# A change to a kernel

A Trainium2 kernel in raw Bass. Each change is traced through the code before it is run; then its result is given, and at the end why.

## The inputs

From the reference program:

~~~python
kernel_name = 'mk_decoder_postln_d1_seqx_r2_e0f250'
~~~

The reference program's inputs, by name, type and shape:

~~~text
x: float32 [8, 512, 512]
ctx_1024: float32 [8, 512, 512]
L0_attn_decay_logit: float32 [512]
L0_attn_W: float32 [512, 512]
L0_attn_b: float32 [512]
L0_attn_conv_w: float32 [512, 1, 5]
L0_attn_conv_b: float32 [512]
L0_xattn_igate_w: float32 [8, 1536]
L0_xattn_igate_b: float32 [8]
L0_xattn_fgate_w: float32 [8, 1536]
L0_xattn_fgate_b: float32 [8]
L0_xattn_ln_scale: float32 [512]
L0_ffn_r1_w: float32 [256, 518]
L0_ffn_r1_b: float32 [256]
L0_ffn_r2_w: float32 [32, 256]
L0_ffn_w_up: float32 [32, 2048, 512]
L0_ffn_w_down: float32 [32, 512, 1024]
L0_ffn_a_up: float32 [16, 256, 512]
L0_ffn_a_down: float32 [16, 512, 128]
~~~

## The kernel

This version passes the check below. Parts that the changes do not touch are left out, as marked.

~~~python
from contextlib import ExitStack
import concourse.bass as bass
from concourse import mybir
F32 = mybir.dt.float32
BF16 = mybir.dt.bfloat16
I32 = mybir.dt.int32
U32 = mybir.dt.uint32
ALU = mybir.AluOpType
ACT = mybir.ActivationFunctionType
AX = mybir.AxisListType
P = 128
NB, T, D = 8, 512, 512
C = D // P
TB = T // P
NT = NB * TB
TAPS, PAD = 5, 2
NH, DH = 8, 64
NE, NG = 32, 16
RH = D // 2
RM = RH // P
INTER, AINT = 1024, 128
J = INTER // P
CAP = int(1.25 * NB * T / NE)
CAP2 = CAP - P
NTOK = NB * T
NSTAT = 6
GATE = 40
GROW = 72
NP = NH // 2
VW = DH + 1
# ... lines 31 to 36 left out
MAXBIT = 29
class Batch:
    def __init__(self, t, off):
        self.t, self.off, self.slot = t, off, off % 2
    def __add__(self, k):
        return Batch(self.t, self.off + k)
    def __sub__(self, k):
        return Batch(self.t, self.off - k)
    def line(self, per, k=0):
        fixed = self.off * per + k
        return fixed if isinstance(self.t, int) else self.t * per + fixed
    def landed(self, dmas=1):
        fixed = 16 * dmas * (self.off // 2 + 1)
        return fixed if isinstance(self.t, int) else self.t * (8 * dmas) + fixed
class Steps:
    def __init__(self, sem, names, lead=0):
        self.sem, self.names, self.lead, self.next = sem, names, lead, 0
        self.index = {n: i for i, n in enumerate(names)}
# ... lines 55 to 58 left out
    def at(self, name, b):
        per = len(self.names)
        return self.sem, b.line(per, self.lead * per + self.index[name] + 1)
# ... lines 62 to 67 left out
    def take(self, *shape, dt=F32):
        n = 1
        for s in shape:
            n *= s
        words = n if dt != BF16 else (n + 1) // 2
        at, self.used = self.used, self.used + words + words % 2
        assert self.used <= self.size, (self.used, self.size)
        v = self.arena[:, at:at + words]
        if dt != F32:
            v = v.bitcast(dt)
        if len(shape) == 2:
            v = v.rearrange("p (a b) -> p a b", a=shape[0])
        if len(shape) == 3:
            v = v.rearrange("p (a b c) -> p a b c", a=shape[0], b=shape[1])
        return v
def run_pipeline(step):
    for n in range(NB + 2):
        step(Batch(0, n), a=n < NB, s=1 <= n <= NB, r=n >= 2, x1=n + 1 < NB, x2=n + 2 < NB)
def run_experts(eng, expert):
    expert(Batch(0, 0), True, False)
    expert(Batch(0, 1), False, False)
    with eng.Fori(0, (NE - 4) // 2) as i:
        t = i * 2
        for p in range(2):
            expert(Batch(t, 2 + p), False, False)
    expert(Batch(0, NE - 2), False, False)
    expert(Batch(0, NE - 1), False, True)
def decoder_kernel(nc, xT_d, kT_d, v_d, decay_d, WT_d, b_d, cw_d, cb_d, wi_d, wf_d, ib_d, fb_d, ln_d,
# ... lines 96 to 101 stand in the diff
            return ctx.enter_context(nc.semaphore(name))
        every = {e: [] for e in ("tensor", "vector", "scalar", "pool")}
        def steps(name, names, lead=3):
            p = Steps(sem(name), names, lead)
            every[name.split("_")[-1]].append(p)
            return p
        held = sem("held")
        def hold(eng):
            eng.sem_inc(held, 1)
# ... lines 111 to 115 left out
        keep_t = ctx.enter_context(nc.sbuf_tensor("keep", [P, 1684], F32))
        one = [ctx.enter_context(nc.psum_tensor(f"bank{i}", [P, 512], F32)) for i in range(4)]
        two = [ctx.enter_context(nc.psum_tensor(f"banks{i}", [P, 1024], F32)) for i in range(2)]
        bank = one + [t[:, k * 512:(k + 1) * 512] for t in two for k in range(2)]
        keep = Room(keep_t, 1684)
        ident = keep.take(P)
        ones = keep.take(1)
        negh = keep.take(TB)
        posh = keep.take(TB)
        sc_all = keep.take(NT // 4, 4 * NE)
        w_all = keep.take(NT, 2)
# ... lines 127 to 132 stand in the diff
        idx_s = [keep.take(2, dt=I32) for _ in range(2)]
        room = Room(arena, ROOM)
        WT = room.take(C, D)
        wgq = room.take(C, 32)
        wgk = room.take(C, 32)
        gsum = room.take(GATE)
        gpart = room.take(T)
        gbias = room.take(1)
        a_dec = room.take(C)
# ... lines 142 to 145 left out
        lns = room.take(D)
# ... lines 147 to 158 left out
        x1 = [room.take(TB, D) for _ in range(2)]
        qT = [room.take(C, T) for _ in range(2)]
        kT = [room.take(C, T) for _ in range(2)]
        qs = [room.take(INT) for _ in range(2)]
        va = [room.take(TB, NH * VW + PVN - VW) for _ in range(2)]
        Dm = [room.take(2 * T) for _ in range(2)]
        vw = room.take(TB - 1, NH, VW)
        St = room.take(TB - 1, NP, VW)
        x2 = [room.take(TB, D) for _ in range(2)]
# ... lines 168 to 173 left out
        zeros = room.take(2 * D)
        g_ab, g_rl, g_ig, g_cs, g_m, g_r = (room.take(T) for _ in range(6))
        g_m0 = room.take(T, dt=BF16)
        g_rel = room.take(TB - 1, P)
        Fr = [room.take(INT, dt=BF16) for _ in range(2)]
# ... lines 179 to 181 left out
        bfs = [room.take(T, dt=BF16) for _ in range(2)]
        gcol = [room.take(TB, NH) for _ in range(2)]
        en = [room.take(TB, NH) for _ in range(2)]
# ... lines 185 to 204 left out
        zeros = zeros[:, 0:D]
# ... lines 206 to 214 left out
        Wb = bank[0:2]
        Tb = bank[2]
        Bb = bank[3]
# ... lines 218 to 228 left out
        cs_p = steps("const_pool", ["ident0", "ident"] + [f"sel{q}" for q in range(4)] +
                     [f"selF{q}" for q in range(4)] + ["up0", "up", "identh", "gsum0"] +
                     [f"gs{c}{k}" for c in range(C) for k in range(2)] + ["iota"], 0)
        re_a = steps("ret_scalar", [x for c in range(C) for x in (f"u{c}", f"cv{c}")])
        re_v = steps("ret_vector", [x for c in range(C) for x in
                                    [f"scan{c}"] + [f"tap{k}_{c}" for k in range(TAPS - 1)]])
# ... lines 235 to 240 left out
        ga_t = steps("gate_tensor", ["gates_k", "parts", "gates", "cols"])
# ... lines 242 to 265 left out
        b0 = Batch(0, 0)
        bl = Batch(0, NB - 1)
        xc = xT[:, :, PAD:PAD + T]
        room2 = Room(arena, ROOM)
        wu = [room2.take(C, 2 * INTER) for _ in range(2)]
        wd = [room2.take(J, D) for _ in range(2)]
        au = [room2.take(C, 2 * AINT) for _ in range(2)]
        ad = [room2.take(D) for _ in range(2)]
# ... lines 274 to 290 left out
        emp = room2.take(2 * NE)
        off = room2.take(1)
        slot = room2.take(2, NT)
        shi = room2.take(2, NT)
        slo = room2.take(2, NT)
        tid = room2.take(NT)
        iota_h = room2.take(2 * NE)
        iota_l = room2.take(P)
        iota_s = room2.take(2 * NE)
        LG = 8
# ... lines 301 to 319 stand in the diff
        ld_wd = [sem(f"ld_wdown{i}") for i in range(2)]
        ld_au = [sem(f"ld_aup{i}") for i in range(2)]
        ld_ad = [sem(f"ld_adown{i}") for i in range(2)]
        ld_g = [sem(f"gathered{i}") for i in range(2)]
        st_y = sem("scattered")
        NSEL = MAXBIT + 1
        se_v = steps("sel_vector", ["scT0", "scT1", "thr", "upper"] +
                     [x for i in range(NSEL) for x in (f"cmp{i}", f"bit{i}", f"thr{i}")] +
                     ["gt", "need", "off", "eqthr", "eq", "eqscan", "eqoff", "eqok", "eqsel", "sel", "scan",
                      "selbase", "masked", "posT0", "posT1", "oh0", "pr0", "s0", "oh1", "pr1", "s1",
                      "hi", "lo_", "hi2"], 0)
        se_p = steps("sel_pool", ["blk0", "blk1", "low1", "blk2", "blk3", "low2", "blk4", "blk5", "low3", "blk6",
                                  "blk7", "iotas"], 0)
        se_t = steps("sel_tensor", ["scT0", "scT1"] + [f"cnt{i}" for i in range(NSEL)] +
# ... lines 334 to 347 stand in the diff
        is_p = steps("scatterindex_pool", ["copy"])
        ld_f = [sem(f"ld_fin{i}") for i in range(NB)]
        st_f = sem("st_fin")
        fb_v = steps("finstats_vector", ["bn", "aggr"], 2)
        fi_v = steps("fin_vector", ["out"], 2)
        fi_p = steps("fin_pool", ["eps", "rstd"], 2)
        NCONST = 14
        block = ctx.enter_context(nc.Block())
        @block.sync
        def _(sp):
            for done in st_x2 + st_acc:
                sp.sem_inc(done, 16)
            def load_x(b):
                sp.wait_ge(*re_v.at(f"tap{TAPS - 2}_{C - 1}", b - 1))
                sp.dma_start(xc, xT_d[b.line(1)]).then_inc(ld_x, 16)
            def load_context(b):
                sp.wait_ge(*pv_t.at(f"pv{NP - 1}", b - 2))
                sp.dma_start(kT[b.slot], kT_d[b.line(1)]).then_inc(ld_k[b.slot], 16)
                for tb in range(TB):
                    dst = va[b.slot][:, tb, 0:NH * VW].rearrange("p (h w) -> p h w", h=NH)[:, :, 0:DH]
                    sp.dma_start(dst, v_d[b.line(1), :, tb]).then_inc(ld_v[b.slot], 16)
            def store_x2(b):
                sp.wait_ge(*n3_a.at(f"out{TB - 1}", b))
                for rows, done in ((x2_d, st_x2), (acc_d, st_acc)):
                    dst = rows[0:NTOK].rearrange("(n a p) d -> n p a d", a=TB, p=P)[b.line(1)]
                    sp.dma_start(dst, x2[b.slot]).then_inc(done[b.slot], 16)
            def step(n, a, s, r, x1, x2):
# ... lines 375 to 380 left out
            for dst, src in ((a_dec, decay_d), (cw, cw_d), (cb, cb_d), (rb, b_d)):
                sp.dma_start(dst, src).then_inc(ld_first, 16)
            load_x(b0)
            sp.dma_start(WT, WT_d).then_inc(ld_c, 16)
            sp.wait_ge(*cs_v.at("misc", b0))
            for dst, src in ((wgq[:, :, 0:NH], wi_d[:, 0:C]), (wgk[:, :, 0:NH], wi_d[:, C:2 * C]),
                             (wgv[:, :, 0:NH], wi_d[:, 2 * C:]), (wgq[:, :, NH:2 * NH], wf_d[:, 0:C]),
                             (wgk[:, :, NH:2 * NH], wf_d[:, C:2 * C]), (wgv[:, :, NH:2 * NH], wf_d[:, 2 * C:]),
                             (gbias[0:NH], ib_d), (gbias[32:GATE], fb_d), (lns, ln_d.to_broadcast([P, D])),
                             (r1x, r1x_d), (r1s[0:NSTAT], r1s_d), (r1b, r1b_d), (r2, r2_d)):
                sp.dma_start(dst, src).then_inc(ld_c, 16)
            for rows in (x2_d, acc_d):
                sp.dma_start(rows[NTOK:NTOK + P], zeros).then_inc(st_dum, 16)
                sp.dma_start(rows[NTOK + P:], zeros[0:CAP2]).then_inc(st_dum, 16)
            load_x(b0 + 1)
            sp.wait_ge(*cs_v.at("misc", b0))
            run_pipeline(step)
            sp.wait_ge(*so_v.at("save", bl))
            sp.wait_ge(*ro_t.at("lg", bl))
            for done in st_x2 + st_acc:
                sp.wait_ge(done, 16 * NB // 2 + 16)
            def load_expert(e, pair):
                s = e.slot
                sp.wait_ge(*up_t.at(f"up{J - 1}", e - 2))
# ... lines 405 to 411 stand in the diff
                load_expert(Batch(0, p), 0)
            with sp.Fori(0, NE // 2 - 1) as i:
                t, pair = i * 2, i + 1
                for p in range(2):
                    load_expert(Batch(t, 2 + p), pair)
            sp.wait_ge(st_y, 32 * NE)
            for b in range(NB):
                src = acc_d[0:NTOK].rearrange("(n a p) d -> n p a d", a=TB, p=P)[b]
                sp.dma_start(fin[b], src).then_inc(ld_f[b], 16)
            for b in range(NB):
                sp.wait_ge(*fi_v.at("out", Batch(0, b)))
                sp.dma_start(out_d[b].rearrange("(a p) d -> p a d", p=P), fin[b]).then_inc(st_f, 16)
            sp.wait_ge(st_f, 16 * NB)
        @block.tensor
        def _(pe):
# ... lines 427 to 430 left out
            def broadcast_max(b, h):
# ... lines 432 to 439 left out
                pe.matmul(Bb[:, :], identh, upper_h.rearrange("p a t -> p (a t)"), start=True, stop=False)
                pe.matmul(Bb[:, :], sel[:, h, :], bfs[b.slot], start=False, stop=True).then_inc(bc_t(f"bc{h}"), 1)
            def broadcast_decay(b, j):
# ... lines 443 to 448 left out
                pe.matmul(Bb[:, 0:INT], selF[0:GROW, j, :], Fr[b.slot][0:GROW, :], start=True, stop=True)\
                    .then_inc(fb_t(f"f{j}"), 1)
            def retention(b, tb):
                pe.wait_ge(*re_v.at(f"tap{TAPS - 2}_{C - 1}", b))
# ... lines 453 to 459 left out
                rows = slice(tb * P, (tb + 1) * P)
                for c in range(C):
                    pe.matmul(w[:, :], ST[:, c, rows], WT[:, c, :], start=(c == 0), stop=False)
                for c in range(C):
                    m = pe.matmul(w[:, c * P:(c + 1) * P], cv[:, c, rows], ident, start=False, stop=(c == C - 1))
                m.then_inc(re_t(f"w{tb}"), 1)
            def queries(b, tiles):
                for tb in tiles:
# ... lines 468 to 471 left out
                    for c in range(C):
                        m = pe.transpose(w[:, c * P:(c + 1) * P], x1[b.slot][:, tb, c * P:(c + 1) * P], ident)
# ... lines 474 to 491 left out
            def gate_columns(b):
# ... lines 493 to 495 left out
                for tb in range(TB):
                    m = pe.transpose(Tb[:, tb * GROW:(tb + 1) * GROW], gm[0:GROW, tb * P:(tb + 1) * P],
                                     ident[0:GROW, 0:GROW])
                m.then_inc(ga_t("cols"), 1)
            def state(b):
# ... lines 501 to 508 left out
                for q in range(TB - 1):
# ... lines 510 to 512 left out
                    for h in range(NH):
                        half = slice(h % 2 * DH, h % 2 * DH + DH)
# ... lines 515 to 517 left out
            def scores(b, j):
# ... lines 519 to 522 left out
                for tb in range(TB):
                    rows = slice(tb * P, (tb + 1) * P)
                    for r in range(2):
                        half = slice(r * DH, (r + 1) * DH)
                        m = pe.matmul(Sp[:, r * T + tb * P:r * T + (tb + 1) * P], kT[b.slot][half, j, rows],
                                      qT[b.slot][half, j, rows], start=True, stop=True)
                m.then_inc(at_t(f"s{j}"), 1)
            def values(b, j):
# ... lines 531 to 547 left out
                for q in range(TB - 1):
                    for r in range(2):
                        half = slice(r * DH, (r + 1) * DH)
# ... lines 551 to 554 left out
            def router_in(b, before, tiles):
                for tb in tiles:
# ... lines 557 to 566 left out
                    for c in range(C):
                        m = pe.transpose(w[:, c * P:(c + 1) * P], x2[b.slot][:, tb, c * P:(c + 1) * P], ident)
                    m.then_inc(ro_t(f"x{tb}"), 1)
            def router_stats(b, before):
# ... lines 571 to 577 left out
                for tb in range(TB):
                    m = pe.transpose(Tb[0:NSTAT, tb * P:(tb + 1) * P], st6[:, tb, :], ident)
# ... lines 580 to 596 left out
            def step(n, a, s, r, x1, x2):
# ... lines 598 to 663 left out
            for half in range(2):
                for k in range(4):
                    m = pe.transpose(Wb[half][:, k * P:(k + 1) * P], sc_all[:, half * 4 + k, :], ident)
# ... lines 667 to 671 left out
            last = slice(P - 1, P)
# ... lines 673 to 675 left out
                pe.matmul(Tb[:, 0:1], w, col, start=True, stop=True).then_inc(se_t(name), 1)
            pe.wait_ge(*se_v.at("masked", b0))
            for half in range(2):
                for k in range(4):
                    m = pe.transpose(Wb[half][:, k * P:(k + 1) * P], pos[:, half * 4 + k, :], ident)
                m.then_inc(se_t(f"posT{half}"), 1)
            for i in range(2 * NT // LG):
                pe.wait_ge(*li_v.at(f"t{i}", b0))
                for j in range(LG):
# ... lines 685 to 699 stand in the diff
                    pe.wait_ge(ld_wu[e.slot], e.landed())
                    pe.wait_ge(*xr_a.at("x1", e))
                if j == J:
                    pe.wait_ge(ld_au[e.slot], e.landed())
                if j < 2:
                    pe.wait_ge(*up_v.at(f"mul{J - 1 + j}", e - 1))
                else:
                    pe.wait_ge(*up_v.at(f"mul{j - 2}", e))
                u = Ub[(e.slot * (J + 1) + j) % 2]
                for g in range(2):
                    for c in range(C):
                        w = wu[e.slot][:, c, g * INTER + j * P:g * INTER + (j + 1) * P] if j < J else \
                            au[e.slot][:, c, g * AINT:(g + 1) * AINT]
                        m = pe.matmul(u[:, g * CAP:(g + 1) * CAP], w, xeT[:, c, :], start=(c == 0), stop=(c == C - 1))
                m.then_inc(up_t(f"up{j}"), 1)
            def down(e):
                pe.wait_ge(ld_wd[e.slot], e.landed())
# ... lines 717 to 751 stand in the diff
            act.wait_ge(ld_first, 64)
            act.activation(a_dec, a_dec, ACT.Exp, scale=-1.0).then_inc(cs_a("dec"), 1)
            act.wait_ge(*cs_v.at("tap", b0))
            def inputs(b, c):
                if c == 0:
                    act.wait_ge(ld_x, b.line(16, 16))
                    act.wait_ge(*re_t.at(f"w{TB - 1}", b - 1))
                act.activation(ST[:, c, :], xc[:, c, :], ACT.Identity, scale=a_one[:, c:c + 1])\
                    .then_inc(re_a(f"u{c}"), 1)
                act.activation(cv[:, c, :], xc[:, c, :], ACT.Identity, scale=cw[:, c, PAD:PAD + 1],
                               bias=cb[:, c:c + 1]).then_inc(re_a(f"cv{c}"), 1)
            def raw_rows(b, tb):
# ... lines 764 to 766 left out
                act.activation(raw[:, tb, :], Wb[tb % 2][:, :], ACT.Copy).then_inc(n1_a(f"raw{tb}"), 1)
            def norm1_out(b):
                act.wait_ge(*n1_p.at("shift", b))
                act.wait_ge(*l2_v.at("sum", b - 2))
                for tb in range(TB):
                    act.activation(x1[b.slot][:, tb, :], raw[:, tb, :], ACT.Identity, scale=rs1[:, tb:tb + 1],
# ... lines 773 to 787 left out
            def queries(b):
                act.wait_ge(*qs_v.at(f"qs{NP - 1}", b - 2))
                for tb in range(TB):
                    act.wait_ge(*qt_t.at(f"t{tb}", b))
                    act.activation(qT[b.slot][:, :, tb * P:(tb + 1) * P],
                                   Wb[tb % 2][:, :].rearrange("p (c t) -> p c t", c=C), ACT.Copy)\
                        .then_inc(qt_a(f"q{tb}"), 1)
            def gates_0(b):
                act.wait_ge(*ga_t.at("parts", b))
                act.activation(gpart, Tb[:, :], ACT.Copy).then_inc(ga_a("parts"), 1)
# ... lines 798 to 808 left out
            def gates_3(b):
# ... lines 810 to 812 left out
                act.activation(bfs[b.slot][0:NH], g_m[0:NH], ACT.Copy, scale=-1.0).then_inc(ga_a("hi"), 1)
            def gates_4(b):
                act.wait_ge(*ga_v.at("r1", b))
                act.activation(g_m0[0:NH], g_r[0:NH], ACT.Copy).then_inc(ga_a("m0"), 1)
                act.activation(bfs[b.slot][32:GATE], g_r[0:NH], ACT.Copy).then_inc(ga_a("mid"), 1)
            def gates_f(b):
# ... lines 819 to 822 left out
                act.activation(Fr[b.slot][0:NH], Ff[0:NH], ACT.Copy).then_inc(ga_a("Fhi"), 1)
            def gates_g(b):
                act.wait_ge(*ga_v.at("Fr", b))
                act.activation(Fm[0:NH], g_r[0:NH, 0:INT], ACT.Copy).then_inc(ga_a("Fm"), 1)
                act.activation(Fr[b.slot][32:GATE], g_r[0:NH, 0:INT], ACT.Copy).then_inc(ga_a("Fmid"), 1)
            def gates_5(b):
                act.wait_ge(*ga_t.at("cols", b))
# ... lines 830 to 832 left out
                cols = Tb[:, 0:TB * GROW].rearrange("p (a g) -> p a g", a=TB)
                act.activation(gcol[b.slot], cols[:, :, 0:NH], ACT.Copy).then_inc(ga_a("gcol"), 1)
                act.activation(en[b.slot], cols[:, :, 32:32 + NH], ACT.Exp).then_inc(ga_a("en"), 1)
                act.activation(wcol, cols[:, :, 64:64 + NH], ACT.Exp).then_inc(ga_a("w"), 1)
            def decays(b, h):
# ... lines 838 to 845 left out
                for tb in range(TB):
                    m = act.activation(d[:, tb * P:(tb + 1) * P], Bb[:, tb * P:(tb + 1) * P], ACT.Exp,
                                       bias=gcol[b.slot][:, tb, h:h + 1])
                m.then_inc(at_a(f"exp{h}"), 1)
            def first_state(b):
                act.wait_ge(*st_t.at("p0", b))
                act.activation(St[:, 0].rearrange("p j w -> p (j w)"), Wb[0][:, 0:SW], ACT.Copy).then_inc(st_a("S0"), 1)
            def router_1(b, before):
# ... lines 854 to 856 left out
                for tb in range(TB):
                    act.wait_ge(*ro_t.at(f"x{tb}", b))
                    act.activation(x2T[:, :, tb * P:(tb + 1) * P],
                                   Wb[tb % 2][:, :].rearrange("p (c t) -> p c t", c=C), ACT.Copy)\
                        .then_inc(ro_a(f"x{tb}"), 1)
            def router_stats(b):
                act.wait_ge(*ro_t.at("st", b))
                act.activation(stT[0:NSTAT], Tb[0:NSTAT, :], ACT.Copy).then_inc(ro_a("st"), 1)
# ... lines 865 to 868 left out
            def router_3(b):
                act.wait_ge(*ro_t.at("lg", b))
                act.wait_ge(*ro_v.at("lsub", b - 1))
                act.activation(lg, Wb[0][:, 0:TB * NE].rearrange("p (a e) -> p a e", a=TB), ACT.Copy)\
# ... lines 873 to 876 left out
            def step(n, a, s, r, x1, x2):
# ... lines 878 to 906 left out
                if x1:
# ... lines 908 to 910 left out
                if x1:
# ... lines 912 to 916 left out
                if x1:
# ... lines 918 to 928 left out
                if x1:
# ... lines 930 to 933 left out
                    decays(n, 0)
                    decays(n, 1)
                    first_state(n)
                if r:
                    router_4(n - 2)
            for c in range(C):
                inputs(b0, c)
            act.wait_ge(ld_c, 16 * NCONST)
# ... lines 942 to 952 stand in the diff
                    if j >= 2:
                        act.wait_ge(*up_v.at(f"mul{j - 2}", e))
                    else:
                        act.wait_ge(*up_v.at(f"mul{J - 1 + j}", e - 1))
                    k = (e.slot * (J + 1) + j) % 2
# ... lines 958 to 969 stand in the diff
        def _(dve):
            start(dve, "vector")
            for t in (xT[:, :, 0:PAD], xT[:, :, PAD + T:], wgq, wgk, wgv, gm, Fr[0], Fr[1], stT, r1s, bfs[0], bfs[1], zeros):
                dve.memset(t, 0.0)
            for t in va:
                dve.memset(t[:, :, NH * VW:], 0.0)
                dve.memset(t[:, :, 0:NH * VW].rearrange("p a (h w) -> p a h w", h=NH)[:, :, :, DH:VW], 1.0)
            dve.memset(negh, -0.5)
# ... lines 978 to 981 left out
            dve.tensor_scalar(a_dec, a_dec, 1.0, None, ALU.add).then_inc(cs_v("dec1"), 1)
# ... lines 983 to 985 left out
            dve.tensor_scalar(a_one, a_dec, -1.0, 1.0, ALU.mult, ALU.add)
            dve.tensor_tensor(cb, cb, rb, ALU.add)
            dve.tensor_scalar(cw[:, :, PAD:PAD + 1], cw[:, :, PAD:PAD + 1], 1.0, None, ALU.add).then_inc(cs_v("tap"), 1)
            dve.wait_ge(*cs_v.at("tap", b0))
            def retained(b, c):
                dve.wait_ge(*re_a.at(f"u{c}", b))
                dve.tensor_tensor_scan(ST[:, c, :], a_dec[:, c:c + 1].to_broadcast([P, T]), ST[:, c, :], 0.0,
                                       ALU.mult, ALU.add).then_inc(re_v(f"scan{c}"), 1)
                dve.wait_ge(*re_a.at(f"cv{c}", b))
                for i, k in enumerate(k for k in range(TAPS) if k != PAD):
                    if i:
                        dve.wait_ge(*re_v.at(f"tap{i - 1}_{c}", b))
                    dve.scalar_tensor_tensor(cv[:, c, :], xT[:, c, k:k + T], cw[:, c, k:k + 1], cv[:, c, :],
                                             ALU.mult, ALU.add).then_inc(re_v(f"tap{i}_{c}"), 1)
# ... lines 1000 to 1015 left out
            def scale_queries(b, j):
# ... lines 1017 to 1021 left out
                dve.tensor_tensor(qs[j % 2], qT[b.slot][:, j, P:T], Bb[:, 0:INT], ALU.mult).then_inc(qs_v(f"qs{j}"), 1)
            def weigh_values(b):
# ... lines 1024 to 1026 left out
                src = va[b.slot][:, 0:TB - 1, 0:NH * VW].rearrange("p a (h w) -> p a h w", h=NH)
                dve.tensor_tensor(vw, src, wcol[:, 0:TB - 1].unsqueeze(3).to_broadcast([P, TB - 1, NH, VW]), ALU.mult)\
                    .then_inc(st_v("vw"), 1)
            def later_states(b):
                for q in (1, 2):
# ... lines 1032 to 1041 left out
                    dve.tensor_tensor(St[:, q], St[:, q], new, ALU.add).then_inc(st_v(f"S{q}"), 1)
            def head_out(b, j):
# ... lines 1044 to 1061 left out
                dve.tensor_scalar(den, den, CELL_EPS, None, ALU.add).then_inc(ev_v(f"eps{j}"), 1)
# ... lines 1063 to 1082 left out
            def norm3_sum(b):
# ... lines 1084 to 1086 left out
                for tb in range(TB):
                    m = dve.scalar_tensor_tensor(x2[b.slot][:, tb, :], x2[b.slot][:, tb, :], rs2[:, tb:tb + 1], x1[b.slot][:, tb, :],
                                                 ALU.mult, ALU.add)
# ... lines 1090 to 1099 left out
            def gates_2(b):
# ... lines 1101 to 1103 left out
                dve.tensor_tensor_scan(g_cs[0:NH], g_rl[0:NH], g_ab[0:NH], 0.0, ALU.add, ALU.add).then_inc(ga_v("cum"), 1)
                dve.wait_ge(*ga_v.at("cum", b))
                dve.wait_ge(*ga_t.at("cols", b - 1))
                dve.tensor_tensor(gm[0:NH], g_ig[0:NH], g_cs[0:NH], ALU.add).then_inc(ga_v("g"), 1)
# ... lines 1108 to 1145 left out
            def router_stats(b):
# ... lines 1147 to 1149 left out
                dve.scalar_tensor_tensor(rt, rsum, 1.0 / (D * (D - 1.0)), rsum, ALU.mult, ALU.mult).then_inc(ro_v("msq"), 1)
                dve.wait_ge(*ro_v.at("msq", b))
                dve.scalar_tensor_tensor(rvar, rsq, 1.0 / (D - 1.0), rt, ALU.mult, ALU.subtract).then_inc(ro_v("var"), 1)
                dve.tensor_scalar(st6[:, :, 0], rsum, 1.0 / D, None, ALU.mult)
                dve.wait_ge(*ro_v.at("cnt", b))
                dve.tensor_scalar(st6[:, :, 5], nz, 1.0 / D, None, ALU.mult).then_inc(ro_v("stats"), 1)
# ... lines 1156 to 1162 left out
            def softmax_2(b):
                dve.wait_ge(*ro_a.at("exp", b))
                dve.tensor_reduce(wsum, pr, AX.X, ALU.add).then_inc(so_v("lsum"), 1)
# ... lines 1166 to 1171 left out
            def top_two(b):
# ... lines 1173 to 1179 left out
                dve.tensor_tensor(wsum, top8[:, :, 0], top8[:, :, 1], ALU.add).then_inc(so_v("sum2"), 1)
# ... lines 1181 to 1191 left out
                dve.tensor_tensor(oh0, oh0, oh1, ALU.add).then_inc(so_v("ohs"), 1)
                dve.wait_ge(*so_v.at("ohs", b))
                pair = (b - b.slot).line(NE // 2)
                dve.tensor_tensor(sc_all[:, b.slot * TB:(b.slot + 1) * TB, bass.ds(pair, NE)], oh0, pr, ALU.mult)\
# ... lines 1196 to 1198 left out
            def step(n, a, s, r, x1, x2):
# ... lines 1200 to 1234 left out
                if x1:
# ... lines 1236 to 1244 left out
                if x1:
# ... lines 1246 to 1250 left out
                if x1:
# ... lines 1252 to 1254 left out
                if x1:
# ... lines 1256 to 1264 left out
            for c in range(C):
                retained(b0, c)
                if c == 0:
                    dve.wait_ge(ld_c, 16 * NCONST)
                    dve.tensor_scalar(nbias[32:GATE], gbias[32:GATE], -1.0, None, ALU.mult)
                    dve.tensor_tensor(wgk, wgk, wgv, ALU.add).then_inc(cs_v("gkv"), 1)
            run_pipeline(step)
            dve.wait_ge(*so_v.at("save", bl))
            dve.wait_ge(*se_p.at("iotas", b0))
            for half in range(2):
# ... lines 1275 to 1280 stand in the diff
            dve.tensor_copy(scH, upper).then_inc(se_v("upper"), 1)
            dve.wait_ge(*se_v.at("upper", b0))
            thf = thr.bitcast(F32)
            for i in range(NSEL):
                src, out = (scH, cmpH) if MAXBIT - i >= 16 else (scT, cmpb)
                dve.tensor_scalar(out, src, thf, None, ALU.is_ge, ALU.add, accum_out=cnt).then_inc(se_v(f"cmp{i}"), 1)
                dve.wait_ge(*se_t.at(f"cnt{i}", b0))
                dve.tensor_scalar(bit, Tb[:, 0:1], float(CAP), float(1 << (MAXBIT - i)), ALU.is_lt, ALU.mult)\
# ... lines 1289 to 1294 left out
            dve.tensor_scalar(gt, scT, thf, None, ALU.is_gt, ALU.add, accum_out=cnt).then_inc(se_v("gt"), 1)
            dve.wait_ge(*se_t.at("gtc", b0))
            dve.tensor_scalar(need, Tb[:, 0:1], -1.0, float(CAP), ALU.mult, ALU.add).then_inc(se_v("need"), 1)
            dve.tensor_scalar(off, thf, 0.0, 2.0, ALU.is_equal, ALU.mult).then_inc(se_v("off"), 1)
            dve.wait_ge(*se_v.at("off", b0))
            dve.tensor_tensor(off, off, thf, ALU.add).then_inc(se_v("eqthr"), 1)
# ... lines 1301 to 1306 left out
            dve.tensor_tensor_scan(flat(cmpb), one_row, flat(eq), 0.0, ALU.mult, ALU.add).then_inc(se_v("eqscan"), 1)
# ... lines 1308 to 1310 left out
            dve.tensor_scalar(cmpb, cmpb, base, need, ALU.add, ALU.is_le).then_inc(se_v("eqok"), 1)
# ... lines 1312 to 1314 left out
            dve.tensor_tensor(gt, gt, cmpb, ALU.add).then_inc(se_v("sel"), 1)
            dve.wait_ge(*se_v.at("sel", b0))
            dve.tensor_tensor_scan(flat(pos), one_row, flat(gt), 0.0, ALU.mult, ALU.add).then_inc(se_v("scan"), 1)
# ... lines 1318 to 1320 left out
            dve.scalar_tensor_tensor(pos, pos, base, gt, ALU.add, ALU.mult).then_inc(se_v("masked"), 1)
# ... lines 1322 to 1327 left out
            for k in range(2):
# ... lines 1329 to 1335 left out
                dve.tensor_reduce(slot[:, k, :], ohk, AX.X, ALU.add).then_inc(se_v(f"s{k}"), 1)
            dve.wait_ge(*se_v.at("s1", b0))
            dve.tensor_scalar(shi, slot, float(P), None, ALU.is_gt).then_inc(se_v("hi"), 1)
            dve.wait_ge(*se_v.at("hi", b0))
            dve.scalar_tensor_tensor(slo, shi, -float(P), slot, ALU.mult, ALU.add).then_inc(se_v("lo_"), 1)
            dve.scalar_tensor_tensor(shi, e_all.rearrange("p t k -> p k t"), 2.0, shi, ALU.mult, ALU.add)\
                .then_inc(se_v("hi2"), 1)
            dve.wait_ge(*se_v.at("hi2", b0))
            for i in range(2 * NT // LG):
                k, tiles = i * LG // NT, slice(i * LG % NT, i * LG % NT + LG)
# ... lines 1346 to 1357 left out
                dve.tensor_tensor(hh[:, :, 0, :], hh[:, :, 0, :],
                                  tid[:, tiles].unsqueeze(2).to_broadcast([P, LG, 2 * NE]), ALU.mult)\
                    .then_inc(li_v(f"t{i}"), 1)
            dve.wait_ge(*li_t.at(f"m{2 * NT // LG - 1}", b0))
            dve.tensor_copy(tid_l, Tb[:, 0:2 * NE]).then_inc(lf_v("tid"), 1)
            dve.tensor_copy(w_l, Tb[:, 2 * NE:4 * NE]).then_inc(lf_v("w"), 1)
            dve.wait_ge(*lf_v.at("tid", b0))
            dve.tensor_scalar(emp, tid_l, 0.0, None, ALU.is_equal).then_inc(lf_v("empty"), 1)
# ... lines 1366 to 1384 stand in the diff
                    if j < J:
                        dve.tensor_tensor(hact[:, j, :], sg[k], u, ALU.mult).then_inc(up_v(f"mul{j}"), 1)
                    else:
                        dve.scalar_tensor_tensor(hact[:, j, :], sg[k], A_SCALE, u, ALU.mult, ALU.mult)\
                            .then_inc(up_v(f"mul{j}"), 1)
                    if j == 1 and not first:
                        rows_out(e - 1)
            run_experts(dve, expert)
            rows_out(Batch(0, NE - 1))
            for i in range(NB + 1):
                if i < NB:
                    b, p = Batch(0, i), i % 2
# ... lines 1397 to 1405 left out
                if i:
                    b, p = Batch(0, i - 1), (i - 1) % 2
# ... lines 1408 to 1413 left out
        def _(pool):
            start(pool, "pool")
            def select(ap, pattern, base_, mult, op, fill, done):
                pool.affine_select(out=ap, in_=ap, pattern=pattern, compare_op=op, fill=fill, base=base_,
                                   channel_multiplier=mult).then_inc(done, 1)
            pool.memset(ident, 0.0).then_inc(cs_p("ident0"), 1)
            pool.wait_ge(*cs_p.at("ident0", b0))
            select(ident, [[-1, P]], 0, 1, ALU.not_equal, 1.0, cs_p("ident"))
# ... lines 1422 to 1434 left out
            select(upper_h, [[0, TB], [1, P]], 0, -1, ALU.is_ge, MASKED, cs_p("up"))
            pool.tensor_copy(identh, ident).then_inc(cs_p("identh"), 1)
# ... lines 1437 to 1446 left out
            def power(var, rs, eps, done_eps, wait_eps, done):
                pool.tensor_scalar(rs, var, eps, None, ALU.add).then_inc(done_eps, 1)
                pool.wait_ge(*wait_eps)
                pool.tensor_tensor(rs, rs, negh, ALU.pow).then_inc(done, 1)
            def affine(mv, rs, nb, done, b, tail):
                pool.tensor_scalar(rs, mv[:, :, 1], LN_EPS, None, ALU.add).then_inc(done("eps" + tail), 1)
# ... lines 1453 to 1464 left out
            def gate_chunks(b):
                pool.wait_ge(*ga_v.at("max", b))
                pool.wait_ge(*ga_t.at("cols", b - 1))
# ... lines 1468 to 1477 left out
            def step(n, a, s, r, x1, x2):
# ... lines 1479 to 1486 left out
                    pool.wait_ge(*n1_a.at(f"out{TB - 1}", n - 1))
                    affine(mv1, rs1, nb1, n1_p, n, "")
                if r:
                    roots(n - 2)
                if a:
                    gate_chunks(n)
            run_pipeline(step)
            pool.wait_ge(*so_v.at("save", bl))
            pool.wait_ge(*ro_t.at("lg", bl))
            for done in st_x2 + st_acc:
                pool.wait_ge(done, 16 * NB // 2 + 16)
            pool.memset(blk, 0.0)
            pool.memset(low, 0.0).then_inc(se_p("blk0"), 1)
            for i, d in enumerate((0, -1, 1, -2, 2, -3, 3)):
                pool.wait_ge(*se_p.at(f"blk{i}", b0))
                if d < 0:
                    select(low, [[-1, P]], -32 * d, 1, ALU.not_equal, 1.0, se_p(f"low{-d}"))
                select(blk, [[-1, P]], -32 * d, 1, ALU.not_equal, 1.0, se_p(f"blk{i + 1}"))
            pool.iota(iota_l, pattern=[[1, P]], base=1, channel_multiplier=0, allow_small_or_imprecise_dtypes=True)
            pool.iota(iota_h, pattern=[[1, 2 * NE]], base=0, channel_multiplier=0, allow_small_or_imprecise_dtypes=True)
            pool.iota(tid, pattern=[[P, NT]], base=1, channel_multiplier=1, allow_small_or_imprecise_dtypes=True)
            pool.iota(iota_s.rearrange("p (e k) -> p e k", k=2), pattern=[[0, NE], [P, 2]], base=NTOK + 1,
                      channel_multiplier=1, allow_small_or_imprecise_dtypes=True).then_inc(se_p("iotas"), 1)
            def columns(e, ix, done):
                pool.tensor_copy(ix[e.slot], idx_l.rearrange("p (e k) -> p e k", k=2)[:, e.line(1)]).then_inc(done, 1)
            def gather(e):
                pool.wait_ge(*xr_t.at("x1", e - 2))
# ... lines 1514 to 1522 stand in the diff
                    pool.wait_ge(st_y, e.line(32))
                columns(e, idx_s, is_p("copy"))
# ... lines 1525 to 1534 stand in the diff
            gather(b0)
            gather(b0 + 1)
            for p in range(2):
                scatter(Batch(0, p))
                gather(Batch(0, 2 + p))
            with pool.Fori(0, (NE - 4) // 2) as i:
                t = i * 2
                for p in range(2):
                    scatter(Batch(t, 2 + p))
                    gather(Batch(t, 4 + p))
            for p in range(2):
                scatter(Batch(0, NE - 2 + p))
            for i in range(NB):
                b, p = Batch(0, i), i % 2
# ... lines 1549 to 1551 left out
def kernel(**inputs):
# ... lines 1553 to 1561 left out
    arrays = {
# ... lines 1563 to 1575 left out
        "r1x": chunks(g["ffn_r1_w"][:, :D].T),
        "r1s": g["ffn_r1_w"][:, D:].T,
# ... lines 1578 to 1590 left out
    out = nc.dram_tensor("out", (NB, T, D), F32, kind="ExternalOutput")
# ... lines 1592 to 1594 left out
~~~

## The check

Each version is built for the chip and then run in the instruction-level simulator with its race detector on. The run must end, and the outputs must be finite and agree with the reference within bounds. A version can fail by a data race, a semaphore race, a deadlock, NaN or inf, wrong values, a read of memory that it has not written, or a refusal by the build. The simulator fills memory that was never written with NaN and refuses most reads of bytes that still belong to an earlier tile. The race detector takes semaphore waits and drains, with what follows from them, as order. Queue order serves between TensorE's matmuls and transposes, except in the row-tile case below; on another engine it does not order a compute instruction's write after an earlier compute instruction's read, whatever the distance. It also counts as data races, when nothing orders them, two engines on one PSUM bank and 32-partition quadrant, reads included; two matmuls from different row tiles of one tiling mode into one bank and quadrant; and two Pool instructions in which different Q7 cores both read or both write the same 16 partitions, the cores being counted from each operand's start partition. A wait on an engine's compute instruction covers its earlier compute instructions. Most reads of SBUF or PSUM bytes last written under another tensor's name are refused, padding included.

## Change 1, to the kernel above

~~~diff
--- before.py
+++ after.py
@@ -96,6 +96,7 @@
                    r1x_d, r1s_d, r1b_d, r2_d, wup_d, wdn_d, aup_d, adn_d, out_d):
     x2_d = nc.dram_tensor("x2_rows", (NTOK + CAP, D), F32, kind="Internal").ap()
     acc_d = nc.dram_tensor("acc_rows", (NTOK + CAP, D), F32, kind="Internal").ap()
+    x2_q, acc_q = (t.rearrange("n (g d) -> (n g) d", g=C) for t in (x2_d, acc_d))
     ctx = ExitStack()
     with ctx:
         def sem(name):
@@ -127,6 +128,7 @@
         e_all = keep.take(NT, 2)
         tid_l = keep.take(2 * NE)
         w_l = keep.take(2 * NE)
+        quarter = keep.take(1)
         idx_l = keep.take(2 * NE, dt=I32)
         iota_e = keep.take(NE)
         idx_g = [keep.take(2, dt=I32) for _ in range(2)]
@@ -301,19 +303,17 @@
         Lh = [room2.take(LG, P) for _ in range(2)]
         Hh = [room2.take(LG, 2, 2 * NE) for _ in range(2)]
         room3 = Room(arena, ROOM, late)
-        xg = [room3.take(2, D) for _ in range(2)]
+        xg = [room3.take(D + P) for _ in range(2)]
         xeT = room3.take(C, CAP)
         sg = [room3.take(CAP) for _ in range(2)]
         hact = room3.take(J + 1, CAP)
-        yT = room3.take(C, CAP)
-        yy = [room3.take(2, D) for _ in range(2)]
+        yy = [room3.take(D + P) for _ in range(2)]
         room4 = Room(arena, ROOM)
         fin = [room4.take(TB, D) for _ in range(NB)]
         ln_st = [room4.take(TB, 6) for _ in range(2)]
         ln_mv = [room4.take(TB, 2) for _ in range(2)]
         ln_rs = [room4.take(TB) for _ in range(2)]
         Ub = bank[0:2]
-        Db = bank[2:4]
         Xb = bank[4:6]
         Yb = bank[6:8]
         ld_wu = [sem(f"ld_wup{i}") for i in range(2)]
@@ -334,14 +334,13 @@
                      ["gtc", "eqo", "selo", "posT0", "posT1"], 0)
         li_v = steps("list_vector", [f"{x}{i}" for i in range(2 * NT // LG) for x in ("oh", "w", "t")], 0)
         li_t = steps("list_tensor", [f"m{i}" for i in range(2 * NT // LG)], 0)
-        lf_v = steps("listfin_vector", ["tid", "w", "empty", "fill", "idx"], 0)
+        lf_v = steps("listfin_vector", ["tid", "w", "empty", "fill", "rows", "spread_w", "idx"], 0)
+        lf_t = steps("listfin_tensor", ["spread"], 0)
         up_t = steps("up_tensor", [f"up{j}" for j in range(J + 1)], 2)
         up_a = steps("up_scalar", [f"silu{j}" for j in range(J + 1)], 2)
         up_v = steps("up_vector", [f"mul{j}" for j in range(J + 1)], 2)
         xr_t = steps("rowsin_tensor", ["x0", "x1"], 2)
         xr_a = steps("rowsin_scalar", ["x0", "x1"], 2)
-        dn_t = steps("down_tensor", ["d0", "d1"], 2)
-        dn_a = steps("down_scalar", ["d0", "d1"], 2)
         yr_t = steps("rowsout_tensor", ["y0", "y1"], 2)
         yr_v = steps("rowsout_vector", ["y0", "y1"], 2)
         ig_p = steps("gatherindex_pool", ["copy"])
@@ -405,7 +404,7 @@
                 sp.dma_start(wu[s], wup_d[e.line(1)]).then_inc(ld_wu[s], 16)
                 sp.wait_ge(*up_t.at(f"up{J}", e - 2))
                 sp.dma_start(au[s], aup_d[pair]).then_inc(ld_au[s], 16)
-                sp.wait_ge(*dn_t.at("d1", e - 2))
+                sp.wait_ge(*yr_t.at("y1", e - 2))
                 sp.dma_start(wd[s], wdn_d[e.line(1)]).then_inc(ld_wd[s], 16)
                 sp.dma_start(ad[s], adn_d[pair]).then_inc(ld_ad[s], 16)
             for p in range(2):
@@ -685,15 +684,20 @@
                     m = pe.matmul(Tb[:, 0:4 * NE], Lh[i % 2][:, j], Hh[i % 2][:, j].rearrange("p a b -> p (a b)"),
                                   start=(i + j == 0), stop=(i * LG + j == 2 * NT - 1))
                 m.then_inc(li_t(f"m{i}"), 1)
+            pe.wait_ge(*lf_v.at("rows", b0))
+            for k, src in enumerate((tid_l, w_l)):
+                rest = src.rearrange("p (e k) -> p e k", k=2)[0:CAP2, :, 1]
+                for c in range(C):
+                    m = pe.matmul(Bb[CAP2 * c:CAP2 * (c + 1), k * NE:(k + 1) * NE], ident[0:CAP2, 0:CAP2], rest,
+                                  start=True, stop=True)
+            m.then_inc(lf_t("spread"), 1)
             def rows_in(e):
                 pe.wait_ge(ld_g[e.slot], e.landed(2))
                 for k in range(2):
                     pe.wait_ge(*xr_a.at(f"x{k}", e - 1))
-                    for c in range(2):
-                        ch = slice((2 * k + c) * P, (2 * k + c + 1) * P)
-                        pe.transpose(Xb[k][:, c * CAP:c * CAP + P], xg[e.slot][:, 0, ch], ident)
-                        m = pe.transpose(Xb[k][:, c * CAP + P:(c + 1) * CAP], xg[e.slot][0:CAP2, 1, ch],
-                                         ident[0:CAP2, 0:CAP2])
+                    for c in range(C * k, C + k):
+                        at = c % C * P
+                        m = pe.transpose(Xb[k][:, at:at + P], xg[e.slot][:, c * P:(c + 1) * P], ident)
                     m.then_inc(xr_t(f"x{k}"), 1)
             def up(e, j):
                 if j == 0:
@@ -717,35 +721,24 @@
                 pe.wait_ge(ld_ad[e.slot], e.landed())
                 pe.wait_ge(*up_v.at(f"mul{J}", e))
                 for k in range(2):
-                    pe.wait_ge(*dn_a.at(f"d{k}", e - 1))
-                    for c in range(2):
-                        ch = slice((2 * k + c) * P, (2 * k + c + 1) * P)
-                        for j in range(J + 1):
-                            w = wd[e.slot][:, j, ch] if j < J else ad[e.slot][:, ch]
-                            m = pe.matmul(Db[k][:, c * CAP:(c + 1) * CAP], w, hact[:, j, :], start=(j == 0), stop=(j == J))
-                    m.then_inc(dn_t(f"d{k}"), 1)
-            def rows_out(e):
-                pe.wait_ge(*dn_a.at("d1", e))
-                for k in range(2):
                     pe.wait_ge(*yr_v.at(f"y{k}", e - 1))
-                    for c in range(C):
+                    for j in range(J + 1):
+                        w = wd[e.slot][:, j, :] if j < J else ad[e.slot]
                         if k == 0:
-                            m = pe.transpose(Yb[0][:, c * P:(c + 1) * P], yT[:, c, 0:P], ident)
+                            m = pe.matmul(Yb[0][:, :], hact[:, j, 0:P], w, start=(j == 0), stop=(j == J))
                         else:
-                            m = pe.transpose(Yb[1][0:CAP2, c * P:(c + 1) * P], yT[:, c, P:CAP], ident)
+                            for c in range(C):
+                                m = pe.matmul(Yb[1][CAP2 * c:CAP2 * (c + 1), 0:P], hact[:, j, P:CAP],
+                                              w[:, c * P:(c + 1) * P], start=(j == 0), stop=(j == J))
                     m.then_inc(yr_t(f"y{k}"), 1)
             def expert(e, first, last_):
-                up(e, 0)
-                if not first:
-                    rows_out(e - 1)
-                for j in range(1, J + 1):
+                for j in range(J + 1):
                     up(e, j)
                 if not last_:
                     rows_in(e + 1)
                 down(e)
             rows_in(b0)
             run_experts(pe, expert)
-            rows_out(Batch(0, NE - 1))
         @block.scalar
         def _(act):
             start(act, "scalar")
@@ -942,11 +935,12 @@
             run_pipeline(step)
             def rows_in(e):
                 act.wait_ge(*up_t.at(f"up{J}", e - 1))
-                for k in range(2):
-                    act.wait_ge(*xr_t.at(f"x{k}", e))
-                    act.activation(xeT[:, 2 * k:2 * k + 2, :],
-                                   Xb[k][:, 0:2 * CAP].rearrange("p (c t) -> p c t", c=2), ACT.Copy)\
-                        .then_inc(xr_a(f"x{k}"), 1)
+                act.wait_ge(*xr_t.at("x0", e))
+                act.activation(xeT[:, :, 0:P], Xb[0][:, :].rearrange("p (c t) -> p c t", c=C), ACT.Copy)\
+                    .then_inc(xr_a("x0"), 1)
+                act.wait_ge(*xr_t.at("x1", e))
+                act.activation(xeT[:, :, P:CAP], Xb[1][:, 0:P].rearrange("p (c t) -> p c t", c=C), ACT.Copy)\
+                    .then_inc(xr_a("x1"), 1)
             def expert(e, first, last):
                 for j in range(J + 1):
                     act.wait_ge(*up_t.at(f"up{j}", e))
@@ -958,12 +952,6 @@
                     act.activation(sg[k], Ub[k][:, 0:CAP], ACT.Silu).then_inc(up_a(f"silu{j}"), 1)
                 if not last:
                     rows_in(e + 1)
-                act.wait_ge(*yr_t.at("y1", e - 1))
-                for k in range(2):
-                    act.wait_ge(*dn_t.at(f"d{k}", e))
-                    act.activation(yT[:, 2 * k:2 * k + 2, :],
-                                   Db[k][:, 0:2 * CAP].rearrange("p (c t) -> p c t", c=2), ACT.Copy)\
-                        .then_inc(dn_a(f"d{k}"), 1)
             rows_in(b0)
             run_experts(act, expert)
         @block.vector
@@ -1275,6 +1263,8 @@
                 dve.wait_ge(*se_t.at(f"scT{half}", b0))
                 dve.tensor_copy(scT[:, half * 4:half * 4 + 4, :], Wb[half][:, :].rearrange("p (k t) -> p k t", k=4))\
                     .then_inc(se_v(f"scT{half}"), 1)
+            for c in range(C):
+                dve.memset(quarter[CAP2 * c:CAP2 * (c + 1)], float(c))
             dve.memset(thr, 1 << MAXBIT).then_inc(se_v("thr"), 1)
             dve.wait_ge(*se_v.at("scT1", b0))
             upper = scT.rearrange("p a b -> p (a b)").bitcast(BF16).rearrange("p (n k) -> p n k", k=2)[:, :, 1]
@@ -1366,19 +1356,25 @@
             dve.wait_ge(*lf_v.at("empty", b0))
             dve.tensor_tensor(emp, emp, iota_s, ALU.mult).then_inc(lf_v("fill"), 1)
             dve.wait_ge(*lf_v.at("fill", b0))
-            dve.scalar_tensor_tensor(idx_l, tid_l, -1.0, emp, ALU.add, ALU.add).then_inc(lf_v("idx"), 1)
+            dve.scalar_tensor_tensor(tid_l, tid_l, -1.0, emp, ALU.add, ALU.add).then_inc(lf_v("rows"), 1)
+            dve.wait_ge(*lf_v.at("rows", b0))
+            dve.tensor_copy(idx_l, tid_l)
+            dve.wait_ge(*lf_t.at("spread", b0))
+            dve.tensor_copy(w_l.rearrange("p (e k) -> p e k", k=2)[:, :, 1], Bb[:, NE:2 * NE]).then_inc(lf_v("spread_w"), 1)
+            dve.wait_ge(*lf_v.at("spread_w", b0))
+            dve.tensor_scalar(idx_l.rearrange("p (e k) -> p e k", k=2)[:, :, 1], Bb[:, 0:NE], float(C), quarter,
+                              ALU.mult, ALU.add).then_inc(lf_v("idx"), 1)
             def rows_out(e):
                 dve.wait_ge(*is_p.at("copy", e - 1))
                 w = w_l.rearrange("p (e k) -> p e k", k=2)[:, e.line(1)]
                 dve.wait_ge(*yr_t.at("y0", e))
-                dve.tensor_scalar(yy[e.slot][:, 0, :], Yb[0][:, :], w[:, 0:1], None, ALU.mult).then_inc(yr_v("y0"), 1)
+                dve.tensor_scalar(yy[e.slot][:, 0:D], Yb[0][:, :], w[:, 0:1], None, ALU.mult).then_inc(yr_v("y0"), 1)
                 dve.wait_ge(*yr_t.at("y1", e))
-                dve.tensor_scalar(yy[e.slot][0:CAP2, 1, :], Yb[1][0:CAP2, :], w[0:CAP2, 1:2], None, ALU.mult)\
-                    .then_inc(yr_v("y1"), 1)
+                dve.tensor_scalar(yy[e.slot][:, D:], Yb[1][:, 0:P], w[:, 1:2], None, ALU.mult).then_inc(yr_v("y1"), 1)
             def expert(e, first, last):
                 for j in range(J + 1):
                     if j == 0:
-                        dve.wait_ge(*dn_t.at("d1", e - 1))
+                        dve.wait_ge(*yr_t.at("y1", e - 1))
                     k = (e.slot * (J + 1) + j) % 2
                     dve.wait_ge(*up_a.at(f"silu{j}", e))
                     u = Ub[k][:, CAP:2 * CAP]
@@ -1514,9 +1510,9 @@
                 columns(e, idx_g, ig_p("copy"))
                 pool.wait_ge(*ig_p.at("copy", e))
                 hold(pool)
-                for k, n in enumerate((P, CAP2)):
-                    pool.indirect_dma_start(out=xg[e.slot][0:n, k, :], out_offset=None, in_=x2_d,
-                                            in_offset=bass.IndirectOffsetOnAxis(ap=idx_g[e.slot][0:n, k:k + 1], axis=0))\
+                for k, (cols, rows) in enumerate(((slice(0, D), x2_d), (slice(D, D + P), x2_q))):
+                    pool.indirect_dma_start(out=xg[e.slot][:, cols], out_offset=None, in_=rows,
+                                            in_offset=bass.IndirectOffsetOnAxis(ap=idx_g[e.slot][:, k:k + 1], axis=0))\
                         .then_inc(ld_g[e.slot], 16)
             def scatter(e):
                 if e.off:
@@ -1525,10 +1521,10 @@
                 pool.wait_ge(*is_p.at("copy", e))
                 pool.wait_ge(*yr_v.at("y1", e))
                 hold(pool)
-                for k, n in enumerate((P, CAP2)):
-                    pool.indirect_dma_start(out=acc_d,
-                                            out_offset=bass.IndirectOffsetOnAxis(ap=idx_s[e.slot][0:n, k:k + 1], axis=0),
-                                            in_=yy[e.slot][0:n, k, :], in_offset=None, compute_op=ALU.add)\
+                for k, (cols, rows) in enumerate(((slice(0, D), acc_d), (slice(D, D + P), acc_q))):
+                    pool.indirect_dma_start(out=rows,
+                                            out_offset=bass.IndirectOffsetOnAxis(ap=idx_s[e.slot][:, k:k + 1], axis=0),
+                                            in_=yy[e.slot][:, cols], in_offset=None, compute_op=ALU.add)\
                         .then_inc(st_y, 16)
             pool.wait_ge(*lf_v.at("idx", b0))
             pool.wait_ge(st_dum, 64)
~~~

### Trace

1. The diff in order.
- `x2_q, acc_q`: quarter-row views `[(NTOK+CAP)*4, 128]` of the two DRAM tensors.
- `quarter`: new one-word column in `keep`.
- room3: `xg` and `yy` become D+P = 640 words per slot. `yT` and `Db` (banks 2,3) go.
- Steps: `lf_v` gains `rows`, `spread_w`; `lf_t` is new; `dn_t`, `dn_a` go.
- SP: the `wd` load waits on `yr_t y1`.
- PE: spread matmuls into `Bb` (bank 3); `rows_in` uses five transposes into banks 4,5; `down` writes banks 6,7 directly; `rows_out` goes.
- ACT: `rows_in` is reshaped and the yT copies go.
- DVE: `quarter` memsets, the index and weight spread, `rows_out`, and the hact wait.
- Pool: both gathers and scatters span 128 partitions; the second uses the quarter views.

2. Constants: CAP = int(1.25*4096/32) = 160, CAP2 = 32, C = 4, so `CAP2 * c` is 0, 32, 64, 96. Every new partition slice is one quadrant, and the Trainium skill's TensorE page allows output starts at exactly these partitions.

3. View `"n (g d) -> (n g) d"`: row n, quarter g is view row 4n+g, of 128 words. The largest index should be 4*4255+3 = 17023. The view has 4256*4 = 17024 rows. Empty slots: tid 0 gives 0-1+iota_s, with iota_s = 4097+p+128k; k=1, p=31 gives 4255. In bounds, because only p<32 of k=1 is spread.

4. Does `keep` still fit? Printed takes: ident 128, ones 2, negh 4, posh 4, sc_all 1024, w_all 64, e_all 64, tid_l 64, w_l 64, idx_l 64, iota_e 32, idx_g 4, idx_s 4 = 1522 words. With `quarter` (1 padded to 2) that is 1524 of 1684, i.e. 6096 of 6736 bytes, leaving 640 bytes. Any further `keep.take` stands in left-out lines, so the printed sum closes but the full total cannot be formed. room3 shrinks: xg and yy each lose 2*384 words and yT loses 640.

5. room3's later buffers move down. Could xeT, hact or yy now land on bytes still in use for selection? The value of `late` is left out. Pool waits `lf_v idx` before any gather. PE waits `ld_g` before its transposes, ACT waits `xr_t`, and up, silu and mul follow. So every first room3 write comes after `idx`, whose wait covers all earlier DVE work; PE list reads precede `m{last}`, which DVE waits for. The selection buffers are dead by then.

6. `quarter`: four DVE memsets under its own name, before the `thr` increment. The reader is DVE `tensor_scalar(... float(C), quarter ...)`. Between them, `wait_ge(*se_v.at("upper"))` covers the memsets. An immediate with a `[P,1]` pointer is a legal scalar pair, and the one tensor input is PSUM.

7. Spread, PE side. PE waits `rows`, the fifth lf_v increment, which covers `w_l` (second) and the in-place rewrite of tid_l. `matmul(Bb[32c:32c+32, k*32:(k+1)*32], ident[0:32,0:32], rest)` has K=32, M=32, N=32, always row tile 0, column tile c. For k=1, `start=True` clears the bits that k=0 set in that quadrant. Does that lose the indices? The PSUM page says only bits are cleared, not data, and nothing accumulates afterwards. All 128 partitions × 64 columns are written. Earlier Bb readers (ACT exp, DVE scaling) finish within the pipeline whose results DVE needs before `save`; PE's wait on `rows` comes after that.

8. Spread, DVE side. `tensor_copy(idx_l, tid_l)` follows the `rows` wait. PE and DVE both only read tid_l then. DVE waits `spread`, so its write to w_l k=1 follows PE's read. The `spread_w` wait covers the earlier idx_l copy, so overwriting idx_l k=1 is ordered write after write. Both DVE reads of bank 3 follow the last PE matmul there; later PE code uses banks 0,1,4,5,6,7. Pool's wait on `idx` covers the copy of the k=0 columns. Increment order rows, spread_w, idx matches the name list. The integers stay below 2^24, so converting to int32 is exact.

9. Gather e: DMA 0 fills xg[:,0:512] with rows 0–127 of the expert. DMA 1 puts quarter g of row 128+r at partition 32g+r, columns 512:640. Both have 128 partitions and `ld_g` gains 32, matching `landed(2)` = 32*(off//2+1): 32 for e=0, 64 for e=2. xg reuse waits `xr_t x1` of e-2, which follows the fifth transpose.

10. `rows_in`: k=0 gives c=0..3 at 0,128,256,384 in bank 4; k=1 gives range(4,5), `at` = 4%4*128 = 0, source columns 512:640. Xb[1][f, 32g+r] is feature 128g+f of row 128+r. ACT reads it as (c t), c=4, t=32, into xeT[:, g, 128+r]. That is the layout the up matmuls want. Bank 4 reuse waits xr_a x0 of e-1, bank 5 x1 of e-1. ACT's overwrite of xeT waits `up8` of e-1.

11. `down`: Yb[0] gets hact[:,j,0:128]ᵀ times wd[:,j,:], shape [128,512], one full bank, nine terms. Yb[1]: four groups open together in bank 7, each at 32c. Is a group's partial sum lost to another's start? The PSUM page's zero region is bank × written quadrants, and each group owns a quadrant. The row tile is the same for all (K=128). Partition 32c+r holds quarter c of row 128+r, matching idx and w spread. For j=8, `ad[e.slot]` is [P,512], sliced likewise.

12. Reuse without dn. hact: DVE's j=0 waits `yr_t y1` of e-1, after down(e-1)'s last read. wd and ad: SP waits y1 of e-2. Lead check: yr_t starts from 2*2 = 4; at("y1", -2) = -4+4+2 = 2 and at("y1", -1) = 4 both pass; for e=0 the value is 6, reached after two real increments. ACT's removed waits protected only yT and Db. `sg` is guarded by the retained mul waits.

13. Deadlock? Middle trip e=5. PE up(5,0) needs mul7(4), done in DVE expert 4. DVE j=0 needs y1(4), from down(4), already earlier in PE order. down(4) needs mul8(4) and yr_v y(3), which DVE did at j=1 of expert 4. DVE j=1 of expert 5 then runs rows_out(4). Pool scatter(4) follows, then gather(6), needed by rows_in(6) at the end of PE expert 5. ACT gives silu before rows_in(6). No edge returns. First trip: DVE skips rows_out, and gathers 0 and 1 precede any scatter. Last: PE skips rows_in, DVE's final rows_out(31) waits y1(31), scatter(31) follows, and st_y reaches 32*32 as SP expects.

14. `rows_out`: yy[:,0:512] and yy[:,512:640] are both written on all 128 partitions from fully written PSUM. yy slot reuse rests on is_p copy e-1, which follows `st_y >= 32(e-1)`, thus scatter e-2 landed. PE's down(e+1) waits yr_v of e before overwriting banks 6 and 7.

15. Accumulating scatter: does one DMA repeat a destination? The indices 4*row+c differ for every (r,c). Its partner writes whole rows of other tokens or dummy rows 4096..4223, against 4224..4255. Distinctness comes from the selection giving a token one slot per expert. Successive experts are separated by the full st_y count. The DMA page's warnings on duplicates and overlapping accumulates are respected.

16. End: `fin` overlays the arena after st_y 1024, which implies y1(31), down(31) and the last silu. Nothing from the expert phase remains.

17. No fault follows from the printed lines. The riskiest new access is the DVE overwrite of `w_l` and `idx_l` k=1 around PE's spread reads; `dve.wait_ge(*lf_t.at("spread", b0))` and the `spread_w` wait close it. What remains open is hidden takes in `keep` and builder details of the quarter view. The forecast is a pass.

Verdict before the run: it passes the check (chance of passing: 86 in 100).

### Result

The version passed the check. It also gave the right result on a Trainium2 chip.

## Why change 1 passed

A near version failed with a data race:

~~~text
RaceCondition: Serialization hazard (Pool instruction with Q7 core 0 writing SBUF partitions 32-47 then Pool instruction with Q7 core 2 writing SBUF partitions 32-47): the earlier instruction is Pool instruction #150 and engine Pool is only synchronized with Pool instructions through #148 when the current instruction issues; two Q7 cores both reading, or both writing, the same 16 SBUF partitions at the same time can corrupt data and hang the Pool engine (seen on trn2 hardware). Make the Pool engine wait for the earlier instruction's completion before it issues the current one.
Earlier instruction:
[cut]
~~~

From that version to this one:

~~~diff
--- before.py
+++ after.py
@@ -1264,4 +1264,6 @@
                 dve.tensor_copy(scT[:, half * 4:half * 4 + 4, :], Wb[half][:, :].rearrange("p (k t) -> p k t", k=4))\
                     .then_inc(se_v(f"scT{half}"), 1)
+            for c in range(C):
+                dve.memset(quarter[CAP2 * c:CAP2 * (c + 1)], float(c))
             dve.memset(thr, 1 << MAXBIT).then_inc(se_v("thr"), 1)
             dve.wait_ge(*se_v.at("scT1", b0))
@@ -1490,6 +1492,4 @@
             for done in st_x2 + st_acc:
                 pool.wait_ge(done, 16 * NB // 2 + 16)
-            for c in range(C):
-                pool.memset(quarter[CAP2 * c:CAP2 * (c + 1)], float(c))
             pool.memset(blk, 0.0)
             pool.memset(low, 0.0).then_inc(se_p("blk0"), 1)
~~~

The easiest place to break was the writer of `quarter`. Its four slices start at partitions 0, 32, 64 and 96, and they are written by `dve.memset(quarter[CAP2 * c:CAP2 * (c + 1)], float(c))`. VectorE has no Q7 split, and `dve.wait_ge(*se_v.at("upper", b0))` covers these writes long before `tensor_scalar(..., float(C), quarter, ...)` reads them.

The near version issued the same four memsets on Pool, directly before `pool.memset(blk, 0.0)`, with no wait between. Cores are counted from each operand's start partition. The slice starting at 32 is therefore written by core 0 on partitions 32-47, while a full-height memset starting at 0 gives those partitions to core 2. The message states exactly that: core 0, then core 2, both writing 32-47, with Pool synchronized only through #148 while #150 is open. The text of both instructions is cut, but the partitions fit the c=1 memset, the only one of the four that starts at 32, followed by the `blk` memset. Different bytes do not help, because the message's rule is about two cores on the same 16 partitions. It says this can corrupt data and hang the Pool engine on trn2.

The index and weight spread is separately ordered by the waits on `rows`, `spread` and `spread_w`.

The trace in hindsight. The forecast was right. Step 6 decided it for `quarter`: it named four DVE memsets as the writers and the `upper` wait as their cover. It did not say that the same memsets on Pool would have raced, and step 17 ranked the `w_l` and `idx_l` overwrite as riskiest instead.

The recounts agree: 1522 then 1524 words in `keep`, top view index 17023 of 17024 rows, `yr_t` values 2, 4 and 6, and a final `st_y` of 1024.

The result settles the doubts left open in step 17, hidden takes in `keep` and the quarter view. Step 5 worked around the unprinted `late`, and step 15 took the distinct tokens per expert from selection code that is partly left out.

To carry over. When a change fills a constant in partition slices that start above 0, check which engine writes it: on Pool, a neighbouring instruction with another start partition that also writes the same 16 partitions puts a different Q7 core on them, and the pair needs a completion wait or an explicit drain between them.
